# A change to a kernel

A Trainium2 kernel in raw Bass. Each change is traced through the code before it is run; then its result is given, and at the end why.

## The inputs

The reference program's inputs, by name, type and shape:

~~~text
x: float32 [4, 512, 512]
itok_BxS_13_99985: int32 [4, 512]
ctx_2048: float32 [4, 512, 512]
g_xattn: float32 [2]
g_ffn: float32 [2]
L0_ffn_shared_w1: float32 [2, 512, 352]
L0_ffn_shared_b1: float32 [2, 352]
L0_ffn_shared_w2: float32 [2, 352, 512]
L0_ffn_shared_b2: float32 [2, 512]
L0_ffn_routed_w1: float32 [16, 512, 352]
L0_ffn_routed_b1: float32 [16, 352]
L0_ffn_routed_w2: float32 [16, 352, 512]
L0_ffn_routed_b2: float32 [16, 512]
L0_ffn_centroids: float32 [16, 512]
L0_ffn_bias: float32 [16]
L1_xattn_Wq: float32 [512, 512]
L1_xattn_Wk: float32 [512, 512]
L1_xattn_Wv: float32 [512, 512]
L1_ffn_ln_gamma: float32 [512]
L1_ffn_ln_beta: float32 [512]
L1_ffn_spline_bases: float32 [64, 8, 16]
L1_ffn_spline_slopes: float32 [64, 8, 16]
L1_ffn_output_scale: float32 [64]
~~~

## The kernel

This version passes the check below. Parts that the changes do not touch are left out, as marked.

~~~python
import numpy as np
import concourse.bass as bass
from concourse import mybir
from contextlib import ExitStack
f32 = mybir.dt.float32
f16 = mybir.dt.float16
i32 = mybir.dt.int32
u32 = mybir.dt.uint32
ALU = mybir.AluOpType
ACT = mybir.ActivationFunctionType
AX = mybir.AxisListType
P = 128
BATCH, SEQ, D = 4, 512, 512
TOK = BATCH * SEQ
NT = TOK // P
KD = D // P
E1, RANGE1, TOP1 = 4, 25000 // 4, 3
FF, FB = 352, 3
FLAST = FF - 2 * P
NS, NR, KR = 2, 16, 4
NH, HD = 32, 16
GRID, NTILE, DSL, NCL = 16, 64, 8, 8
# ... lines 23 to 30 stand in the diff
    def __init__(self, half, parity):
        self.half, self.p = half, parity
        self.n = half * 2 + parity
    def back(self, k):
        q = self.p - k
        return It(self.half + (q // 2), q % 2)
# ... lines 37 to 39 left out
    def back(self, k):
        return Single(self.n - k)
class Sync:
    def __init__(self, nc):
        self.nc, self.sems, self.phase = nc, {}, 0
    def sem(self, name):
        if name not in self.sems:
            self.sems[name] = self.nc.alloc_semaphore(f"{name}_{self.phase}")
        return self.sems[name]
# ... lines 49 to 52 left out
    def done(self, ins, name):
        ins.then_inc(self.sem(name), 1)
    def moved(self, ins, name, it):
        ins.then_inc(self.sem(f"{name}{it.p}"), 16)
    def wait(self, eng, name, it, each=1):
        self.reach(eng, name, it, (it.n + 1) * each)
    def wait_moved(self, eng, name, it, each=1):
        self.reach(eng, f"{name}{it.p}", it, (it.half + 1) * (16 * each))
# ... lines 61 to 65 left out
    def static(self, eng):
        eng.sem_inc(self.sem("spare_" + eng_name(eng)), 1)
# ... lines 68 to 72 left out
    def start(self, it):
        if self.k and self.per is None:
            self.per = self.k
        assert self.per is None or self.k in (0, self.per)
        self.it, self.k = it, 0
# ... lines 78 to 86 left out
def pipeline(eng, n, stages, unroll=2):
# ... lines 88 to 112 left out
def build(nc, a, out):
    with ExitStack() as ctx:
        S = Sync(nc)
        def sb(mem, name, shape, dt=f32):
            return mem.enter_context(nc.sbuf_tensor("sb_" + name, shape, dt))
        def ps(mem, name, shape, dt=f32):
            return mem.enter_context(nc.psum_tensor("ps_" + name, shape, dt))
        def dram(name, shape, dt=f32):
# ... lines 121 to 131 stand in the diff
            "x2": dram("x2", (TOK, D)),
            "sign": dram("sign", (D,)),
        }
        K = {
            "ident": sb(ctx, "ident", [P, P], f16),
            "tri": sb(ctx, "tri", [P, P], f16),
            "ones": sb(ctx, "ones", [P, P], f16),
            "iota": sb(ctx, "iota", [P, 16]),
# ... lines 140 to 147 stand in the diff
            "iotan": sb(ctx, "iotan", [1, N2]),
        }
        with ExitStack() as mem:
            W, W1, W2 = KD * D, KD * FF, FB * D
# ... lines 152 to 162 left out
        for phase in (phase_routed, phase_queries):
            phase(nc, S, sb, ps, a, R, K)
# ... lines 165 to 171 stand in the diff
    cum = [sb(mem, tag + f"cum{i}", [P, e]) for i in range(2)]
# ... lines 173 to 196 left out
    if row is not None:
# ... lines 198 to 203 stand in the diff
    line(v.tensor_tensor(posi, pos, sp[:, :], ALU.subtract))
def phase_setup(nc, S, sb, ps, a, R, K, part):
    with ExitStack() as mem:
# ... lines 207 to 210 left out
        tot = sb(mem, "tot", [P, E1, NT])
        inc = [sb(mem, f"inc{i}", [P, E1, NT]) for i in range(2)]
# ... lines 213 to 219 stand in the diff
        pp = ps(mem, "pp", [P, 2, E1 * NT])
        W = KD * D
# ... lines 222 to 225 left out
        blk = mem.enter_context(nc.Block())
        @blk.sync
        def _(e):
# ... lines 229 to 231 left out
                e.dma_start(t[:, :], a["c_" + name]).then_inc(S.sem("su_consts"), 16)
# ... lines 233 to 244 stand in the diff
            line.start(It(0, 0))
            line(v.memset(zero[:, :], 0), "su_zero")
# ... lines 247 to 273 left out
                v.tensor_copy(toks[i][:, :], K["tok"][:, i:i + 1])
# ... lines 275 to 278 left out
        def _(e):
            e.wait_ge(S.sem("su_consts"), 16 * 6)
            e.wait_ge(S.sem("su_onehot"), 1)
            o = oh[:, :, :].rearrange("p e t -> p (e t)")
            e.matmul(pp[:, 0, :], K["tri"][:, :], o, start=True, stop=True)
            e.matmul(pp[:, 1, :], K["ones"][:, :], o, start=True, stop=True).then_inc(S.sem("su_count"), 1)
        @blk.scalar
        def _(e):
            e.wait_ge(S.sem("su_gates"), 16)
            e.activation(K["gate"][:, 0:4], g4[:, :], ACT.Tanh).then_inc(S.sem("su_tanh"), 1)
            e.wait_ge(S.sem("su_tanh"), 1)
            e.activation(K["gate"][:, 4:5], K["gate"][:, 0:1], ACT.Copy, scale=UNSCALE)
            e.activation(K["gate"][:, 5:6], K["gate"][:, 1:2], ACT.Copy, scale=1.0 / SA)
            e.activation(K["gate"][:, 6:7], K["gate"][:, 1:2], ACT.Copy, scale=UNSCALE)
            load_split(S, None, e, None, jobs, stage, "su")
# ... lines 294 to 300 stand in the diff
            e.wait_ge(S.sem("su_scatter"), 16 * NT)
def split_jobs(S, jobs, stage, tag):
    def load(e, n):
        src, hi, lo, cols = jobs[n]
        it = It(n // 2, n % 2)
# ... lines 306 to 308 left out
        src, hi, lo, cols = jobs[n]
        it = It(n // 2, n % 2)
# ... lines 311 to 313 left out
        src, hi, lo, cols = jobs[n]
        it = It(n // 2, n % 2)
# ... lines 316 to 333 left out
    line(v.tensor_scalar(T["xs"][it.p][:, :], x, T["mv"][:, 0:1], T["rs"][:, :], ALU.subtract, ALU.mult), tag + "xs")
def pool_rstd(e, S, T, K, tag, it):
    S.wait(e, tag + "var", it)
    S.done(e.tensor_tensor(T["rstd"][:, :], T["ve"][:, :], K["mhalf"][:, :], ALU.pow), tag + "rstd")
def transposes(e, dst, src, ident, n):
    for j in range(n):
        last = e.transpose(dst[:, j, :], src[:, j * P:(j + 1) * P], ident)
# ... lines 341 to 353 left out
def key_stages(nc, S, sb, ps, mem, R, K, part):
    W = KD * D
# ... lines 356 to 365 left out
        def store(it):
            S.wait(e, "kyvt", it)
            S.static(e)
            S.moved(e.dma_start(R["vst"][bass.ds(it.n, 1)].rearrange("a p c -> (a p) c"), vt[it.p][:, :]), "kyvout", it)
            S.wait(e, "kylo", it)
            S.static(e)
            S.moved(e.dma_start(R["kst"][bass.ds(it.n * P, P), :], kp[it.p][:, :]), "kykout", it)
# ... lines 373 to 395 left out
    def init(line, v):
        line(v.memset(vt[0][:, :], 1.0))
        line(v.memset(vt[1][:, :], 1.0), "ky_init")
# ... lines 399 to 430 left out
def phase_layer1(nc, S, sb, ps, a, R, K, part, shared):
    with ExitStack() as mem:
        ch, cl = part["ctx"]
        idx = [sb(mem, f"l1idx{i}", [P, 1], i32) for i in range(2)]
        x = [sb(mem, f"l1x{i}", [P, D]) for i in range(2)]
        T = {"st": sb(mem, "l1st", [P, 6]), "mv": sb(mem, "l1mv", [P, 2]), "ve": sb(mem, "l1ve", [P, 1]),
             "rstd": sb(mem, "l1rstd", [P, 1]), "rs": sb(mem, "l1rs", [P, 1]),
             "xs": [sb(mem, f"l1xs{i}", [P, D]) for i in range(2)]}
        xhl = [sb(mem, f"l1xhl{i}", [P, 2 * D], f16) for i in range(2)]
        xT = [sb(mem, f"l1xT{i}", [P, 2 * KD, P], f16) for i in range(2)]
# ... lines 441 to 446 left out
        pT = ps(mem, "l1pT", [P, 2 * KD, P], f16)
        pP = [ps(mem, f"l1pP{i}", [P, KD * P]) for i in range(2)]
        pY = ps(mem, "l1pY", [P, D])
        W = KD * D
        W1, W2 = KD * FF, FB * D
# ... lines 452 to 455 left out
        load, high_part, low_part = split_jobs(S, jobs, stage, "sh")
        keys = key_stages(nc, S, sb, ps, mem, R, K, part)
        blk = mem.enter_context(nc.Block())
        @blk.sync
        def _(e):
            def indices(it):
                S.wait_moved(e, "l1gather", it.back(2))
                S.static(e)
                S.moved(e.dma_start(idx[it.p][:, :], R["list1"][bass.ds(it.n * P, P), :]), "l1idx", it)
            def store(it):
                S.wait(e, "l1y", it)
                S.static(e)
                S.moved(e.dma_start(R["y1s"][bass.ds(it.n * P, P), :], y[it.p][:, :]), "l1store", it)
            pipeline(e, N1, [(indices, 0), (store, 6)] + keys["sync"](e) + spread_out(e, load, jobs, 1))
# ... lines 470 to 476 stand in the diff
                S.wait_moved(e, "l1idx", it)
                S.wait(e, "l1xs", it.back(2))
                S.static(e)
                S.moved(e.indirect_dma_start(
                    out=x[it.p][:, :], out_offset=None, in_=a["x"],
                    in_offset=bass.IndirectOffsetOnAxis(ap=idx[it.p][:, :], axis=0)), "l1gather", it)
            pipeline(e, N1, [(lambda it: pool_rstd(e, S, T, K, "l1", it), 1), (gather, 0)] + keys["gpsimd"](e))
        @blk.scalar
        def _(e):
            e.wait_ge(S.sem("ky_init"), 1)
            def yout(it):
                S.wait(e, "l1mm2", it)
                S.wait_moved(e, "l1store", it.back(2))
# ... lines 490 to 521 left out
                low(v.tensor_tensor(xhl[it.p][:, D:], T["xs"][it.p][:, :], xhl[it.p][:, 0:D], ALU.subtract), "l1xl")
# ... lines 523 to 527 left out
            def hidden(it):
                back.start(it)
                S.wait(v, "l1sq", it)
                S.wait(v, "l1hh", it.back(2))
                back(v.tensor_tensor(h[it.p][:, :], sg[it.p][:, :], sq[it.p][:, :], ALU.mult), "l1h")
                S.wait(v, "l1hh", it)
                back(v.tensor_tensor(hl[it.p][:, :], h[it.p][:, :], hh[it.p][:, :], ALU.subtract), "l1hl")
# ... lines 535 to 563 left out
def split_terms(first, second, blocks):
    return [(x, w, k) for k in range(blocks) for x, w in ((first[0], second[0]), (first[0], second[1]), (first[1], second[0]))]
def phase_shared(nc, S, sb, ps, a, R, K, shared):
    W1, W2 = KD * FF, FB * D
    with ExitStack() as mem:
        w1, w2, cen = shared["w1"], shared["w2"], shared["cen"]
        b1r = sb(mem, "shb1r", [P, NS * FB])
        b1 = sb(mem, "shb1", [P, NS * FB])
# ... lines 572 to 583 stand in the diff
        xhl = [sb(mem, f"shxhl{i}", [P, 2 * D], f16) for i in range(2)]
        xT = [sb(mem, f"shxT{i}", [P, 2 * KD, P], f16) for i in range(2)]
# ... lines 586 to 588 left out
        xo = [sb(mem, f"shxo{i}", [P, D]) for i in range(2)]
        sig = [sb(mem, f"shsig{i}", [P, NR]) for i in range(2)]
        sc = sb(mem, "shsc", [P, NR])
        top = sb(mem, "shtop", [P, 8])
# ... lines 593 to 595 left out
        m = [sb(mem, f"shm{i}", [P, NR], f16) for i in range(2)]
# ... lines 597 to 603 stand in the diff
        pH = [ps(mem, f"shpH{i}", [P, FB * P]) for i in range(NS)]
        pY = [ps(mem, f"shpY{i}", [P, D]) for i in range(2)]
        pR = ps(mem, "shpR", [P, NR])
        pC = ps(mem, "shpC", [P, 2, NR])
        blk = mem.enter_context(nc.Block())
        @blk.sync
        def _(e):
            e.dma_start(b1r[:, :], a["sb1"]).then_inc(S.sem("sh_small"), 16)
            e.dma_start(bias[:, :], bass.AP(a["bias"].tensor, 0, [[0, P], [1, NR]])).then_inc(S.sem("sh_small"), 16)
            def load(it):
# ... lines 614 to 616 left out
            def store_norm(it):
# ... lines 618 to 629 stand in the diff
        def _(e):
            def gather(it):
# ... lines 632 to 637 left out
                S.moved(e.indirect_dma_start(
                    out=y1[it.p][:, :], out_offset=None, in_=R["y1s"],
                    in_offset=bass.IndirectOffsetOnAxis(ap=pidx[it.p][:, :], axis=0)), "shgather", it)
# ... lines 641 to 654 stand in the diff
                S.wait(e, "shr1", it.back(2))
# ... lines 656 to 659 left out
            for p in range(2):
                S.wait_moved(e, "shscatter", It(NT // 2 - 1, p), KR)
# ... lines 662 to 692 left out
        def _(v):
# ... lines 694 to 701 left out
            stats, front, low, rt, back, last_, fin = (Line(S, v, f"shdve{i}") for i in range(7))
            def spread(it):
                stats.start(it)
                S.wait(v, "shx1", it)
                row_stats(stats, v, S, T, x1[it.p][:, :], "sh")
# ... lines 707 to 713 stand in the diff
                S.wait(v, "shxh", it)
                low(v.tensor_tensor(xhl[it.p][:, D:], T["xs"][it.p][:, :], xhl[it.p][:, 0:D], ALU.subtract), "shxl")
            def choose(it):
# ... lines 717 to 726 left out
                with nc.allow_low_precision(reason="sums of at most one one"):
                    rt(v.tensor_reduce(m[it.p][:, :], oh[it.p][:, :, :].rearrange("p k e -> p e k"), AX.X, ALU.add), "shm")
# ... lines 729 to 736 stand in the diff
                last_(v.tensor_tensor(pos[:, :], pC[:, 0, :], base[:, :], ALU.add))
# ... lines 738 to 745 stand in the diff
                S.wait(v, "shhh", it)
                S.wait(v, "shdown", it.back(2))
                back(v.tensor_tensor(hl[it.p][:, :, :], h[it.p][:, :, :], hh[it.p][:, :, :], ALU.subtract), "shhl")
            def finish(it):
# ... lines 750 to 757 stand in the diff
            tail = Line(S, v, "shtail")
            tail.start(It(0, 0))
# ... lines 760 to 766 stand in the diff
                S.wait(e, "shxT", it)
                S.wait(e, "shsig", it.back(1))
                xs = (xT[it.p][:, 0:KD, :], xT[it.p][:, KD:, :])
                terms = split_terms(xs, cen, KD)
# ... lines 771 to 787 left out
            def down(it):
                S.wait(e, "shhl", it)
                S.wait(e, "shxo", it.back(2))
# ... lines 791 to 802 left out
def phase_routed(nc, S, sb, ps, a, R, K):
    W1, W2 = KD * FF, FB * D
    EW = 2 * (W1 + W2)
    NP = 4
# ... lines 807 to 834 stand in the diff
                at = expert(n)[1]
                S.wait(e, "rohi", it.back(2), 2)
                S.moved(e.dma_start(raw[:, bass.ds(at, W1)], a["rw1"][bass.ds(n, 1)].rearrange("e p c -> (e p) c")), "roraw", it)
                S.moved(e.dma_start(raw[:, bass.ds(at + W1, W2)], a["rw2"][bass.ds(n, 1)].rearrange("e p c -> (e p) c")), "roraw", it)
            def small(it):
                for j, (src, cols, at, _, _) in enumerate(pieces):
                    n = (it.n - direct) * 2 * NP + j
# ... lines 842 to 881 stand in the diff
                S.wait(e, "rolo", it.back(2), 2)
# ... lines 883 to 886 left out
            def small(it):
                for j, (src, cols, at, o, _) in enumerate(pieces):
# ... lines 889 to 891 left out
                        e.wait_ge(S.sem("rolo"), 2 * (it.n - 1))
# ... lines 893 to 934 stand in the diff
                    v.wait_ge(S.sem("rohi"), it.n * 2 + i + 1)
                    S.done(v.scalar_tensor_tensor(wt[:, bass.ds(to + o + cols, cols)], raw[:, bass.ds(at + x, cols)], SW,
                                                  wt[:, bass.ds(to + o, cols)], ALU.mult, ALU.subtract), "rolo")
            def small(it):
                for j, (src, cols, at, o, half) in enumerate(pieces):
                    v.wait_ge(S.sem("roph"), (it.n - direct) * 2 * NP + j + 1)
                    o = it.n * EW + o
# ... lines 942 to 1001 stand in the diff
             "xs": [sb(mem, f"quxs{i}", [P, D]) for i in range(2)]}
        xhl = [sb(mem, f"quxhl{i}", [P, 2 * D], f16) for i in range(2)]
        xT = [sb(mem, f"quxT{i}", [P, 2 * KD, P], f16) for i in range(2)]
# ... lines 1005 to 1009 left out
        pT = [ps(mem, f"qupT{i}", [P, 2 * KD, P], f16) for i in range(2)]
        pQ = [ps(mem, f"qupQ{i}", [P, D]) for i in range(2)]
        jobs = [(a["wqT"], wq[0][:, :], wq[1][:, :], W)]
        blk = mem.enter_context(nc.Block())
        @blk.sync
        def _(e):
            load_split(S, e, None, None, jobs, stage, "qw")
# ... lines 1017 to 1023 stand in the diff
                S.moved(e.dma_start(R["x2"][bass.ds(it.n * P, P), :], x2[it.p][:, :]), "quxout", it)
            def store(it):
                S.wait(e, "qulo", it)
                S.static(e)
                S.moved(e.dma_start(R["qst"][bass.ds(it.n * P, P), :], qp[it.p][:, :]), "ququt", it)
            pipeline(e, NT, [(load, 0), (store_x, 1), (store, 6)])
            for p in range(2):
                S.wait_moved(e, "quxout", It(NT // 2 - 1, p))
# ... lines 1032 to 1053 stand in the diff
            def high(it):
# ... lines 1055 to 1074 left out
        def _(v):
            load_split(S, None, None, v, jobs, stage, "qw")
# ... lines 1077 to 1089 stand in the diff
                row_stats(stats, v, S, T, x2[it.p][:, :], "qu")
# ... lines 1091 to 1125 left out
def phase_attention(nc, S, sb, ps, a, R, K, out):
    G = NH // 4
    NG = BATCH * G
    with ExitStack() as keep:
        o = sb(keep, "o", [P, NT * D])
        ident = sb(keep, "ident32", [P, P])
        oh = sb(keep, "laoh", [P, NT * NTILE])
        xs = sb(keep, "laxs", [P, NT * DSL])
        lo, hi = sb(keep, "lalo", [P, NT]), sb(keep, "lahi", [P, NT])
        kept = (oh, xs, lo, hi)
        with ExitStack() as mem:
# ... lines 1137 to 1148 left out
            def _(e):
                e.dma_start(ident[:, :], a["c_ident32"]).then_inc(S.sem("at_ident"), 16)
# ... lines 1151 to 1204 left out
            def _(e):
                pipeline(e, NG, choice["gpsimd"](e))
# ... lines 1207 to 1245 left out
    oh, xs, lo, hi = kept
# ... lines 1247 to 1252 left out
    xin = sb(mem, "laxin", [P, D])
# ... lines 1254 to 1326 left out
            one(v.scalar_tensor_tensor(x3[:, :], o[:, bass.ds(t.n * D, D)], K["gate"][:, 2:3], xin[:, :],
                                       ALU.mult, ALU.add), "lax3")
# ... lines 1329 to 1334 left out
            two(v.scalar_tensor_tensor(o[:, bass.ds(t.n * D, D)], z[:, :], K["gate"][:, 3:4], x3[:, :], ALU.mult, ALU.add))
# ... lines 1336 to 1364 left out
def phase_last(nc, S, sb, ps, a, R, K, o, ident, kept, out):
    BIG = 1e30
    oh, xs, lo, hi = kept
    with ExitStack() as mem:
# ... lines 1369 to 1388 left out
        pH = [ps(mem, f"lapH{i}", [P, 1024], f16)[:, 0:P] for i in range(2)]
        pT = [[ps(mem, f"lapT{i}{j}", [P, 512]) for j in range(2)] for i in range(2)]
        blk = mem.enter_context(nc.Block())
        TG = DSL * GRID
# ... lines 1393 to 1404 left out
        def _(e):
            e.wait_ge(S.sem("ladelta"), 1)
            finish(e, 1)
        @blk.sync
        def _(e):
# ... lines 1410 to 1413 left out
            def store(it):
                e.wait_ge(S.sem(f"lares{it.p}"), it.half + 1)
                S.static(e)
                S.moved(e.dma_start(out[bass.ds(it.n * P, P), :], o[:, bass.ds(it.n * D, D)]), "laout", it)
            pipeline(e, NT, [(store, 0)])
            for p in range(2):
                S.wait_moved(e, "laout", It(NT // 2 - 1, p))
        @blk.scalar
        def _(e):
            def turn(it):
                S.wait(e, "laH", it)
                S.wait(e, "laT", it.back(2))
                S.done(e.activation(ohT[it.p][:, :], pH[it.p], ACT.Copy), "laohT")
            pipeline(e, NT // 2, [(turn, 0)])
# ... lines 1428 to 1478 left out
            tail(v.tensor_scalar(osc[:, :], osc[:, :], K["gate"][:, 3:4], None, ALU.mult))
# ... lines 1480 to 1483 left out
        def _(e):
            for i in range(2):
                e.wait_ge(S.sem(f"laext{i}"), 1)
                e.transpose(pE[:, i, :], ext[i][:, :], ident[:, :]).then_inc(S.sem("laE"), 1)
            for i in range(2):
                e.wait_ge(S.sem("lacol1"), 1)
                e.transpose(pB[:, i, :], colb[i][:, :], ident[0:NTILE, 0:NTILE]).then_inc(S.sem("laB"), 1)
# ... lines 1491 to 1496 left out
            def look(it):
                S.wait(e, "laohT", it)
                S.wait(e, "lapick", it.back(2))
                for j in range(2):
                    r = slice(NTILE * j, NTILE * j + NTILE)
                    last = e.matmul(pT[it.p][j][:, 0:2 * TG + 1], ohT[it.p][r, :], tab[r, :], start=True, stop=True)
                S.done(last, "laT")
            pipeline(e, NT // 2, [(turn, 0), (look, 1)])
def layout(x, itok, ctx, gx, gf, sw1, sb1, sw2, sb2, rw1, rb1, rw2, rb2, cen, bias, wq, wk, wv,
           gamma, beta, bases, slopes, oscale):
    def rows(w):
        w = w.reshape(w.shape[:-2] + (w.shape[-2] // P, P, w.shape[-1]))
        return np.ascontiguousarray(np.swapaxes(w, -3, -2)).reshape(w.shape[:-3] + (P, -1))
    def second(w, b):
        z = np.zeros(w.shape[:-2] + (FB * P - FF - 1, w.shape[-1]), w.dtype)
        return rows(np.concatenate([w, b[..., None, :], z], axis=-2))
    def column(b):
        z = np.zeros(b.shape[:-1] + (FB * P - FF,), b.dtype)
        b = np.concatenate([b, z], axis=-1)
        return np.ascontiguousarray(b.reshape(-1, P).T)
# ... lines 1517 to 1519 left out
    return {
        "x": x.reshape(TOK, D),
        "ids": np.ascontiguousarray(itok.reshape(NT, P).T),
# ... lines 1523 to 1529 stand in the diff
        "gamma": gamma.reshape(1, D), "beta": beta.reshape(1, D),
# ... lines 1531 to 1534 left out
        "c_tri": (rowi[:, None] < rowi[None, :]).astype(np.float16),
# ... lines 1536 to 1541 stand in the diff
    import concourse.bacc as bacc
# ... lines 1543 to 1557 left out
~~~

## The check

Each version is built for the chip and then run in the instruction-level simulator with its race detector on. The run must end, and the outputs must be finite and agree with the reference within bounds. A version can fail by a data race, a semaphore race, a deadlock, NaN or inf, wrong values, a read of memory that it has not written, or a refusal by the build. The simulator fills memory that was never written with NaN and refuses most reads of bytes that still belong to an earlier tile.

## Change 1, to the kernel above

~~~diff
--- before.py
+++ after.py
@@ -23,8 +23,10 @@
 EPS = 1e-5
 EPS_RMS = 1e-6
 CAP = TOK
-N1 = NT + E1
-N2 = NT * KR + NR
+N1 = NT + E1 - 1
+N2 = NT * KR + NR - 1
+LIST2 = NR * CAP + (N2 + 1) * P
+ROWS = TOK + P
 SA, SW = 16.0, 64.0
 UNSCALE = 1.0 / (SA * SW)
 class It:
@@ -121,11 +123,11 @@
             return nc.dram_tensor(name, shape, dt).ap()
         R = {
             "list1": dram("list1", (N1 * P, 1), i32),
-            "list2": dram("list2", (NR * CAP + N2 * P, 1), i32),
+            "list2": dram("list2", (LIST2, 2), i32),
             "y1s": dram("y1s", (N1 * P, D)),
-            "xn2": dram("xn2", (TOK, 2 * D), f16),
-            "x2a": dram("x2a", (TOK, D)),
-            "ys": dram("ys", (N2 * P, D)),
+            "xn2": dram("xn2", (ROWS, 2 * D), f16),
+            "x2a": dram("x2a", (ROWS, D)),
+            "x2b": dram("x2b", (ROWS, D)),
             "kst": dram("kst", (TOK, 4 * D), f16),
             "vst": dram("vst", (NT, P, NH * (HD + 1))),
             "qst": dram("qst", (TOK, 4 * D), f16),
@@ -140,8 +142,6 @@
             "tok": sb(ctx, "tok", [P, NT], i32),
             "gate": sb(ctx, "gate", [P, 8]),
             "pos1": sb(ctx, "pos1", [P, NT], i32),
-            "pos2": sb(ctx, "pos2", [P, NT * KR], i32),
-            "g2f": sb(ctx, "g2f", [P, NT * KR]),
             "tab1": sb(ctx, "tab1", [1, N1], i32),
             "tab2": sb(ctx, "tab2", [1, 2, N2], i32),
             "mhalf": sb(ctx, "mhalf", [P, 1]),
@@ -165,7 +165,7 @@
             S.clear()
         phase_attention(nc, S, sb, ps, a, R, K, out)
 def make_table(line, v, mem, sb, tag, e, n, count, K, expert, row, pos, posi):
-    cols = pos.shape[1]
+    cols = pos.shape[1] if posi is not None else 1
     gt = sb(mem, tag + "gt", [P, e, 16])
     lim = sb(mem, tag + "lim", [P, 16])
     nt = sb(mem, tag + "nt", [P, e])
@@ -198,6 +198,8 @@
         line(v.tensor_tensor(ge[:, :, :], ge[:, :, :], bcast(skip[0:1, 0:1], [(0, n), (1, e)]), ALU.mult))
         line(v.tensor_reduce(st[:, :], ge[:, :, :], AX.X, ALU.add))
         line(v.scalar_tensor_tensor(row, K["iotan"][0:1, 0:n], float(P), st[:, :], ALU.mult, ALU.add))
+    if posi is None:
+        return
     line(v.tensor_tensor(gp[:, :, :], bcast(pos, [(1, cols), (0, e)]), bcast(end[:, 0:1], [(0, cols), (1, e)]), ALU.is_ge))
     line(v.tensor_tensor(gp[:, :, :], gp[:, :, :], bcast(skip[:, 0:1], [(0, cols), (1, e)]), ALU.mult))
     line(v.tensor_reduce(sp[:, :], gp[:, :, :], AX.X, ALU.add))
@@ -213,7 +215,7 @@
         pos = sb(mem, "pos", [P, E1, NT])
         sel = sb(mem, "sel", [P, E1, NT])
         posf = sb(mem, "posf", [P, NT])
-        zero = sb(mem, "zero", [P, (NR * CAP + N2 * P) // P], i32)
+        zero = sb(mem, "zero", [P, D], i32)
         posb = [sb(mem, f"posb{i}", [P, 1], i32) for i in range(NT)]
         toks = [sb(mem, f"toks{i}", [P, 1], i32) for i in range(NT)]
         g4 = sb(mem, "g4", [P, 4])
@@ -233,12 +235,15 @@
             e.dma_start(ids[:, :], a["ids"]).then_inc(S.sem("su_ids"), 16)
             e.dma_start(g4[:, :], bass.AP(a["gates"].tensor, 0, [[0, P], [1, 4]])).then_inc(S.sem("su_gates"), 16)
             e.wait_ge(S.sem("su_zero"), 1)
-            for name in ("list1", "list2"):
-                rows = R[name].shape[0]
-                e.dma_start(R[name].rearrange("(p c) o -> p (c o)", p=P), zero[:, 0:rows // P])\
-                    .then_inc(S.sem("su_list0"), 16)
+            e.dma_start(R["list1"].rearrange("(p c) o -> p (c o)", p=P), zero[:, 0:N1]).then_inc(S.sem("su_list0"), 16)
+            e.dma_start(R["list2"].rearrange("(p c) o -> p (c o)", p=P), a["c_list2"]).then_inc(S.sem("su_list2"), 16)
+            for name in ("x2a", "x2b"):
+                e.dma_start(R[name][TOK:, :], zero[:, :].bitcast(f32)).then_inc(S.sem("su_dummy"), 16)
+            e.dma_start(R["xn2"][TOK:, :], zero[:, :].bitcast(f16)).then_inc(S.sem("su_dummy"), 16)
             load_split(S, e, None, None, jobs, stage, "su")
-            e.wait_ge(S.sem("su_list0"), 32)
+            e.wait_ge(S.sem("su_list0"), 16)
+            e.wait_ge(S.sem("su_list2"), 16)
+            e.wait_ge(S.sem("su_dummy"), 48)
         @blk.vector
         def _(v):
             line = Line(S, v, "su_dve")
@@ -294,7 +299,7 @@
         @blk.gpsimd
         def _(e):
             e.wait_ge(S.sem("su_pos"), 1)
-            e.wait_ge(S.sem("su_list0"), 32)
+            e.wait_ge(S.sem("su_list0"), 16)
             for i in range(NT):
                 e.indirect_dma_start(out=R["list1"], out_offset=bass.IndirectOffsetOnAxis(ap=posb[i][:, :], axis=0),
                                      in_=toks[i][:, :], in_offset=None).then_inc(S.sem("su_scatter"), 16)
@@ -470,7 +475,7 @@
             for p in range(2):
                 S.wait_moved(e, "kyvout", It(NT // 2 - 1, p))
                 S.wait_moved(e, "kykout", It(NT // 2 - 1, p))
-                S.wait_moved(e, "l1store", It(N1 // 2 - 1, p))
+                S.wait_moved(e, "l1store", It((N1 - 1 - p) // 2, p))
         @blk.gpsimd
         def _(e):
             def gather(it):
@@ -572,12 +577,12 @@
         bias = sb(mem, "shbias", [P, NR])
         base = sb(mem, "shbase", [P, NR])
         pidx = [sb(mem, f"shpidx{i}", [P, 1], i32) for i in range(2)]
-        tokb = [sb(mem, f"shtok{i}", [P, 1], i32) for i in range(2)]
+        entry = [sb(mem, f"shentry{i}", [P, KR, 2], i32) for i in range(2)]
         posb = [sb(mem, f"shposb{i}", [P, KR], i32) for i in range(2)]
         xin = [sb(mem, f"shxin{i}", [P, D]) for i in range(2)]
         y1 = [sb(mem, f"shy1{i}", [P, D]) for i in range(2)]
         x1 = [sb(mem, f"shx1{i}", [P, D]) for i in range(2)]
-        r1 = sb(mem, "shr1", [P, NT * D])
+        r1 = [sb(mem, f"shr1{i}", [P, D]) for i in range(2)]
         T = {"st": sb(mem, "shst", [P, 6]), "mv": sb(mem, "shmv", [P, 2]), "ve": sb(mem, "shve", [P, 1]),
              "rstd": sb(mem, "shrstd", [P, 1]), "rs": sb(mem, "shrs", [P, 1]),
              "xs": [sb(mem, f"shxs{i}", [P, D]) for i in range(2)]}
@@ -597,7 +602,6 @@
         pos = sb(mem, "shpos", [P, NR])
         pk = sb(mem, "shpk", [P, KR, NR])
         pf = sb(mem, "shpf", [P, KR])
-        pos2f = sb(mem, "shpos2f", [P, NT * KR])
         gs = sb(mem, "shgs", [P, 1])
         gr = sb(mem, "shgr", [P, 1])
         pT = [ps(mem, f"shpT{i}", [P, 2 * KD, P], f16) for i in range(2)]
@@ -618,12 +622,17 @@
                 S.wait(e, "shxl", it)
                 S.static(e)
                 S.moved(e.dma_start(R["xn2"][bass.ds(it.n * P, P), :], xhl[it.p][:, :]), "shxnout", it)
+            def store_residual(it):
+                S.wait(e, "shr1", it)
+                S.static(e)
+                S.moved(e.dma_start(R["x2b"][bass.ds(it.n * P, P), :], r1[it.p][:, :]), "shr1out", it)
             def store(it):
                 S.wait(e, "shxo", it)
                 S.static(e)
                 S.moved(e.dma_start(R["x2a"][bass.ds(it.n * P, P), :], xo[it.p][:, :]), "shstore", it)
-            pipeline(e, NT, [(load, 0), (store_norm, 2), (store, 6)])
+            pipeline(e, NT, [(load, 0), (store_norm, 2), (store_residual, 2), (store, 6)])
             for p in range(2):
+                S.wait_moved(e, "shr1out", It(NT // 2 - 1, p))
                 S.wait_moved(e, "shstore", It(NT // 2 - 1, p))
                 S.wait_moved(e, "shxnout", It(NT // 2 - 1, p))
         @blk.gpsimd
@@ -641,14 +650,14 @@
             def scatter(it):
                 S.wait_moved(e, "shscatter", it.back(2), KR)
                 S.static(e)
-                S.done(e.tensor_copy(tokb[it.p][:, :], K["tok"][:, bass.ds(it.n, 1)]), "shtokb")
+                S.done(e.tensor_copy(entry[it.p][:, :, 0], K["tok"][:, bass.ds(it.n, 1)].to_broadcast((P, KR))), "shtokb")
                 S.wait(e, "shtokb", it)
                 S.wait(e, "shposb", it)
                 S.static(e)
                 for k in range(KR):
                     S.moved(e.indirect_dma_start(
                         out=R["list2"], out_offset=bass.IndirectOffsetOnAxis(ap=posb[it.p][:, k:k + 1], axis=0),
-                        in_=tokb[it.p][:, :], in_offset=None), "shscatter", it)
+                        in_=entry[it.p][:, k, :], in_offset=None), "shscatter", it)
             def first_residual(it):
                 S.wait_moved(e, "shgather", it)
                 S.wait_moved(e, "shxin", it)
@@ -707,7 +716,8 @@
             def norm(it):
                 front.start(it)
                 normed(front, v, S, T, x1[it.p][:, :], "sh", it)
-                front(v.scalar_tensor_tensor(r1[:, bass.ds(it.n * D, D)], T["xs"][it.p][:, :], K["gate"][:, 5:6],
+                S.wait_moved(v, "shr1out", it.back(2))
+                front(v.scalar_tensor_tensor(r1[it.p][:, :], T["xs"][it.p][:, :], K["gate"][:, 5:6],
                                              x1[it.p][:, :], ALU.mult, ALU.add), "shr1")
             def parts(it):
                 low.start(it)
@@ -729,8 +739,9 @@
                 rt(v.tensor_reduce(gs[:, :], top[:, 0:KR], AX.X, ALU.add))
                 rt(v.tensor_scalar(gs[:, :], gs[:, :], 1e-8, None, ALU.max))
                 rt(v.reciprocal(gr[:, :], gs[:, :]))
-                rt(v.tensor_scalar(K["g2f"][:, bass.ds(it.n * KR, KR)], top[:, 0:KR],
-                                   gr[:, :], K["gate"][:, 1:2], ALU.mult, ALU.mult))
+                S.wait_moved(v, "shscatter", it.back(2), KR)
+                rt(v.tensor_scalar(entry[it.p][:, :, 1].bitcast(f32), top[:, 0:KR],
+                                   gr[:, :], K["gate"][:, 6:7], ALU.mult, ALU.mult))
             def place(it):
                 last_.start(it)
                 S.wait(v, "shcount", it)
@@ -738,8 +749,6 @@
                 last_(v.tensor_tensor(base[:, :], pC[:, 1, :], base[:, :], ALU.add), "shbase")
                 last_(v.tensor_tensor(pk[:, :, :], oh[it.p][:, :, :], bcast(pos[:, 0:1], [(0, KR), (1, NR)]), ALU.mult))
                 last_(v.tensor_reduce(pf[:, :], pk[:, :, :], AX.X, ALU.add))
-                last_(v.tensor_copy(pos2f[:, bass.ds(it.n * KR, KR)], pf[:, :]))
-                S.wait_moved(v, "shscatter", it.back(2), KR)
                 last_(v.tensor_copy(posb[it.p][:, :], pf[:, :]), "shposb")
             def hidden(it):
                 back.start(it)
@@ -750,8 +759,7 @@
                 fin.start(it)
                 S.wait(v, "shdown", it)
                 S.wait_moved(v, "shstore", it.back(2))
-                fin(v.scalar_tensor_tensor(xo[it.p][:, :], pY[it.p][:, :], K["gate"][:, 6:7], r1[:, bass.ds(it.n * D, D)],
-                                           ALU.mult, ALU.add), "shxo")
+                fin(v.tensor_scalar(xo[it.p][:, :], pY[it.p][:, :], K["gate"][:, 6:7], None, ALU.mult), "shxo")
             pipeline(v, NT, [(spread, 2), (finish, 6), (norm, 2), (place, 5), (parts, 2),
                              (choose, 4), (hidden, 4)])
             v.wait_ge(S.sem("shbase"), NT)
@@ -760,7 +768,7 @@
             cnt = sb(mem, "shcnt", [P, NR])
             tail(v.scalar_tensor_tensor(cnt[:, :], K["iota"][:, :], -float(CAP), base[:, :], ALU.mult, ALU.add))
             make_table(tail, v, mem, sb, "t2", NR, N2, cnt[:, :], K, K["tab2"][0:1, 0, :], K["tab2"][0:1, 1, :],
-                       pos2f[:, :], K["pos2"][:, :])
+                       None, None)
         @blk.tensor
         def _(e):
             def up(it):
@@ -807,28 +815,26 @@
     with ExitStack() as mem:
         wt = sb(mem, "rowt", [P, NR * EW], f16)
         raw = wt[:, :].bitcast(f32)
-        b1 = sb(mem, "rob1", [P, FF])
+        b1 = sb(mem, "rob1", [P, NR * FB])
         piece = [sb(mem, f"ropiece{i}", [P, W2 // NP]) for i in range(2)]
-        last_row = R["list2"].shape[0] - P
         direct = NR - 2
         pieces = [("rw1", W1 // NP, c, c, W1) for c in range(0, W1, W1 // NP)]
         pieces += [("rw2", W2 // NP, c, 2 * W1 + c, W2) for c in range(0, W2, W2 // NP)]
-        idx = [sb(mem, f"roidx{i}", [P, 1], i32) for i in range(2)]
+        entry = sb(mem, "roentry", [P, N2, 2], i32)
         xg = [sb(mem, f"roxg{i}", [P, 2 * D], f16) for i in range(2)]
         xT = [sb(mem, f"roxT{i}", [P, 2 * KD, P], f16) for i in range(2)]
-        h = sb(mem, "roh", [P, FF + 1])
-        hhl = [sb(mem, f"rohhl{i}", [P, 2, FF + 2], f16) for i in range(2)]
-        hT = sb(mem, "rohT", [P, 2 * FB, P], f16)
-        y = sb(mem, "roy", [P, D])
+        h = sb(mem, "roh", [P, FB * P])
+        hhl = [sb(mem, f"rohhl{i}", [P, 2, FB * P], f16) for i in range(2)]
+        y = [sb(mem, f"roy{i}", [P, D]) for i in range(2)]
         pT = [ps(mem, f"ropT{i}", [P, 2 * KD, P], f16) for i in range(2)]
-        pH = [ps(mem, f"ropH{i}", [P, FF]) for i in range(2)]
-        pUw = ps(mem, "ropU", [P, FB * P])
-        pU = pUw[:, :].bitcast(f16).rearrange("p (b n) -> p b n", n=P)
+        pH = [ps(mem, f"ropH{i}", [P, FB * P]) for i in range(2)]
         pY = [ps(mem, f"ropY{i}", [P, D]) for i in range(2)]
         halves = ((0, 0, W1), (2 * W1, W1, W2))
         blk = mem.enter_context(nc.Block())
         def expert(n):
             return n * EW, (n + 2) * (EW // 2)
+        def look(e, it):
+            return e.value_load(K["tab2"][0:1, 0, bass.ds(it.n, 1)], min_val=0, max_val=NR - 1)
         @blk.sync
         def _(e):
             def weights(n, it):
@@ -842,40 +848,41 @@
                     if n >= 2:
                         e.wait_ge(S.sem("ropl"), n - 1)
                     e.dma_start(piece[j % 2][:, 0:cols], a[src][it.n][:, at:at + cols]).then_inc(S.sem(f"ropiece{j % 2}"), 16)
-            def indices(it):
-                row = e.value_load(K["tab2"][0:1, 1, bass.ds(it.n, 1)], min_val=0, max_val=last_row)
+            def entries(it):
+                row = e.value_load(K["tab2"][0:1, 1, bass.ds(it.n, 1)], min_val=0, max_val=LIST2 - P)
                 S.wait_moved(e, "rogather", it.back(2))
                 S.static(e)
-                S.moved(e.dma_start(idx[it.p][:, :], R["list2"][bass.ds(row, P), :]), "roidx", it)
-            def store(it):
-                S.wait(e, "roy", it)
-                S.static(e)
-                S.moved(e.dma_start(R["ys"][bass.ds(it.n * P, P), :], y[:, :]), "rostore", it)
-            def bias(it):
-                ex = e.value_load(K["tab2"][0:1, 0, bass.ds(it.n, 1)], min_val=0, max_val=NR - 1)
-                S.wait(e, "robias", it.back(1))
-                S.static(e)
-                e.dma_start(b1[:, :], a["rb1"][bass.ds(ex, 1), :].to_broadcast((P, FF))).then_inc(S.sem("rob1"), 16)
-            ahead = 1
+                S.moved(e.dma_start(entry[:, bass.ds(it.n, 1), :].rearrange("p n c -> p (n c)"), R["list2"][bass.ds(row, P), :]),
+                        "roentry", it)
+            e.dma_start(b1[:, :], a["rb1"]).then_inc(S.sem("rob1"), 16)
             weights(0, It(0, 0))
-            for n in range(1, ahead):
-                weights(n, It(n // 2, n % 2))
-            pipeline(e, N2, [(bias, 3), (indices, 0), (store, 6),
-                             (lambda it: weights(it.n, it), -ahead, ahead, direct), (small, 0, direct, NR)])
+            pipeline(e, N2, [(entries, 0), (lambda it: weights(it.n, it), -1, 1, direct), (small, 0, direct, NR)])
+        @blk.gpsimd
+        def _(e):
+            for n in range(N2 + 4):
+                if n < N2:
+                    it = It(n // 2, n % 2)
+                    S.wait_moved(e, "roentry", it)
+                    S.wait(e, "roT", it.back(2))
+                    S.moved(e.indirect_dma_start(
+                        out=xg[it.p][:, :], out_offset=None, in_=R["xn2"],
+                        in_offset=bass.IndirectOffsetOnAxis(ap=entry[:, n, 0:1], axis=0)), "rogather", it)
+                if n >= 4:
+                    it = It((n - 4) // 2, n % 2)
+                    S.wait(e, "roy", it)
+                    S.wait_moved(e, "roadd", it.back(2))
+                    S.moved(e.indirect_dma_start(
+                        out=R["x2b" if it.p else "x2a"],
+                        out_offset=bass.IndirectOffsetOnAxis(ap=entry[:, n - 4, 0:1], axis=0),
+                        in_=y[it.p][:, :], in_offset=None, compute_op=ALU.add), "roadd", it)
             for p in range(2):
-                S.wait_moved(e, "rostore", It(N2 // 2 - 1, p))
-        @blk.gpsimd
-        def _(e):
-            def gather(it):
-                S.wait_moved(e, "roidx", it)
-                S.wait(e, "roT", it.back(2))
-                S.static(e)
-                S.moved(e.indirect_dma_start(
-                    out=xg[it.p][:, :], out_offset=None, in_=R["xn2"],
-                    in_offset=bass.IndirectOffsetOnAxis(ap=idx[it.p][:, :], axis=0)), "rogather", it)
-            pipeline(e, N2, [(gather, 0)])
+                S.wait_moved(e, "roadd", It((N2 - 1 - p) // 2, p))
         @blk.scalar
         def _(e):
+            ex = {}
+            e.wait_ge(S.sem("rob1"), 16)
+            S.done(e.activation(b1[:, :], b1[:, :], ACT.Copy, scale=SA), "rob1s")
+            e.wait_ge(S.sem("rob1s"), 1)
             e.wait_ge(S.sem("ro_init"), 1)
             def high(it):
                 S.wait_moved(e, "roraw", it, 2)
@@ -893,42 +900,38 @@
                     S.done(e.activation(wt[:, it.n * EW + o:it.n * EW + o + cols], piece[j % 2][:, 0:cols], ACT.Copy, scale=SW), "roph")
             def yout(it):
                 S.wait(e, "rodown", it)
-                S.wait_moved(e, "rostore", it.back(1))
-                S.done(e.activation(y[:, :], pY[it.p][:, :], ACT.Copy, scale=UNSCALE), "roy")
+                S.wait_moved(e, "roadd", it.back(2))
+                gate = entry[:, bass.ds(it.n, 1), 1].bitcast(f32)
+                S.done(e.activation(y[it.p][:, :], pY[it.p][:, :], ACT.Copy, scale=gate), "roy")
+            def choose(it):
+                ex["bias"] = look(e, it)
             def hidden(it):
-                S.wait(e, "robias", it)
-                S.done(e.activation(h[:, 0:FF], h[:, 0:FF], ACT.Relu, scale=SA), "roh")
+                S.wait(e, "roup", it)
+                S.wait(e, "rohl", it.back(1))
+                S.static(e)
+                for f in range(FB):
+                    n = FLAST if f == FB - 1 else P
+                    last = e.activation(h[0:n, f * P:(f + 1) * P], pH[it.p][0:n, f * P:(f + 1) * P], ACT.Relu,
+                                        bias=b1[0:n, bass.ds(ex["bias"] * FB + f, 1)], scale=UNSCALE * SA)
+                S.done(last, "roh")
                 S.wait(e, "roh", it)
-                S.wait(e, "roU", it.back(2))
-                S.done(e.activation(hhl[it.p][:, 0, 0:FF + 1], h[:, :], ACT.Copy), "rohh")
-            pipeline(e, N2, [(yout, 6), (hidden, 3), (high, 0, 0, direct), (small, 0, direct, NR)])
+                S.wait(e, "rodown", it.back(2))
+                S.done(e.activation(hhl[it.p][:, 0, :], h[:, :], ACT.Copy), "rohh")
+            pipeline(e, N2, [(choose, 3), (hidden, 3), (yout, 4), (high, 0, 0, direct), (small, 0, direct, NR)])
         @blk.vector
         def _(v):
             init = Line(S, v, "roinit")
             init.start(It(0, 0))
-            init(v.memset(h[:, FF:], SA))
-            init(v.memset(pUw[:, :], 0.0), "ro_init")
-            mid, pre, back, last = (Line(S, v, f"rodve{i}") for i in range(4))
+            init(v.memset(h[:, :], 0.0))
+            init(v.memset(h[FLAST:FLAST + 1, 2 * P:], SA), "ro_init")
             def evacuate(it):
-                mid.start(it)
                 S.wait(v, "roT", it)
                 S.wait(v, "roup", it.back(2))
-                mid(v.tensor_copy(xT[it.p][:, :, :], pT[it.p][:, :, :]), "roxT")
-            def hidden(it):
-                pre.start(it)
-                S.wait(v, "roup", it)
-                S.wait(v, "rohl", it.back(1))
-                v.wait_ge(S.sem("rob1"), (it.n + 1) * 16)
-                pre(v.scalar_tensor_tensor(h[:, 0:FF], pH[it.p][:, :], UNSCALE, b1[:, :], ALU.mult, ALU.add), "robias")
+                S.done(v.tensor_copy(xT[it.p][:, :, :], pT[it.p][:, :, :]), "roxT")
             def parts(it):
-                back.start(it)
                 S.wait(v, "rohh", it)
-                back(v.tensor_tensor(hhl[it.p][:, 1, 0:FF + 1], h[:, :], hhl[it.p][:, 0, 0:FF + 1], ALU.subtract), "rohl")
-            def turned(it):
-                last.start(it)
-                S.wait(v, "roU", it)
-                S.wait(v, "rodown", it.back(1))
-                last(v.tensor_copy(hT[:, :, :], pU[:, :, :]), "rohT")
+                S.wait(v, "rodown", it.back(2))
+                S.done(v.tensor_tensor(hhl[it.p][:, 1, :], h[:, :], hhl[it.p][:, 0, :], ALU.subtract), "rohl")
             def low(it):
                 to, at = expert(it.n)
                 for i, (o, x, cols) in enumerate(halves):
@@ -942,60 +945,52 @@
                     last = v.scalar_tensor_tensor(wt[:, o + half:o + half + cols], piece[j % 2][:, 0:cols], SW,
                                                   wt[:, o:o + cols], ALU.mult, ALU.subtract)
                     S.done(last, "ropl")
-            pipeline(v, N2, [(evacuate, 2), (hidden, 3), (turned, 4), (parts, 3), (low, 0, 0, direct), (small, 0, direct, NR)])
+            pipeline(v, N2, [(evacuate, 2), (parts, 3), (low, 0, 0, direct), (small, 0, direct, NR)])
         @blk.tensor
         def _(e):
             ex = {}
-            def look(it):
-                for name, tile in (("up", it), ("down", it.back(2))):
+            def choose(it):
+                for name, tile in (("up", it), ("down", it.back(1))):
                     if not isinstance(tile.n, int) or 0 <= tile.n < N2:
-                        ex[name] = e.value_load(K["tab2"][0:1, 0, bass.ds(tile.n, 1)], min_val=0, max_val=NR - 1)
+                        ex[name] = look(e, tile)
             def ready(it):
                 S.wait(e, "rolo", it, 2)
             def small_ready(it):
                 e.wait_ge(S.sem("ropl"), 2 * NP * (it.n - direct + 1))
             def up(it):
                 S.wait(e, "roxT", it)
-                S.wait(e, "robias", it.back(2))
+                S.wait(e, "roh", it.back(2))
                 xs = (xT[it.p][:, 0:KD, :], xT[it.p][:, KD:, :])
-                terms = split_terms(xs, (0, W1), KD)
-                for j, (x, w, k) in enumerate(terms):
-                    last = e.matmul(pH[it.p][:, :], x[:, k, :], wt[:, bass.ds(ex["up"] * EW + (w + k * FF), FF)],
-                                    start=j == 0, stop=j == len(terms) - 1)
+                for f in range(FB):
+                    n = FLAST if f == FB - 1 else P
+                    terms = split_terms((0, W1), xs, KD)
+                    for j, (w, x, k) in enumerate(terms):
+                        last = e.matmul(pH[it.p][0:n, f * P:(f + 1) * P],
+                                        wt[:, bass.ds(ex["up"] * EW + (w + k * FF + f * P), n)], x[:, k, :],
+                                        start=j == 0, stop=j == len(terms) - 1)
                 S.done(last, "roup")
-            def turn_hidden(it):
-                S.wait(e, "rohl", it)
-                S.wait(e, "rohT", it.back(1))
-                for i in range(2):
-                    for f in range(FB):
-                        n = FLAST + 1 if f == FB - 1 else P
-                        last = e.transpose(pU[0:n, i * FB + f, :], hhl[it.p][:, i, f * P:f * P + n], K["ident"][:, :])
-                S.done(last, "roU")
             def turn(it):
                 S.wait_moved(e, "rogather", it)
                 S.wait(e, "roxT", it.back(2))
                 S.done(transposes(e, pT[it.p], xg[it.p], K["ident"][:, :], 2 * KD), "roT")
             def down(it):
-                S.wait(e, "rohT", it)
+                S.wait(e, "rohl", it)
                 S.wait(e, "roy", it.back(2))
-                terms = split_terms((0, FB), (0, W2), FB)
+                terms = split_terms((0, 1), (0, W2), FB)
                 for j, (x, w, k) in enumerate(terms):
                     n = FLAST + 1 if k == FB - 1 else P
-                    last = e.matmul(pY[it.p][:, :], hT[0:n, x + k, :],
+                    last = e.matmul(pY[it.p][:, :], hhl[it.p][0:n, x, k * P:(k + 1) * P],
                                     wt[0:n, bass.ds(ex["down"] * EW + (2 * W1 + w + k * D), D)],
                                     start=j == 0, stop=j == len(terms) - 1)
                 S.done(last, "rodown")
-            pipeline(e, N2, [(look, 3, 0, N2 + 2), (turn, 2), (ready, 3, 0, direct), (small_ready, 3, direct, NR), (up, 3),
-                             (turn_hidden, 4), (down, 5)],
-                     unroll=4)
+            pipeline(e, N2, [(turn, 2), (choose, 3, 0, N2 + 1), (ready, 3, 0, direct), (small_ready, 3, direct, NR),
+                             (up, 3), (down, 4)], unroll=4)
 def phase_queries(nc, S, sb, ps, a, R, K):
     W = KD * D
     with ExitStack() as mem:
         wq = [sb(mem, f"quw{i}", [P, W], f16) for i in range(2)]
         stage = [sb(mem, f"qustage{i}", [P, W]) for i in range(2)]
-        pidx = [sb(mem, f"qupidx{i}", [P, KR], i32) for i in range(2)]
-        xin = [sb(mem, f"quxin{i}", [P, D]) for i in range(2)]
-        yg = [sb(mem, f"quyg{i}", [P, KR, D]) for i in range(2)]
+        xin = [sb(mem, f"quxin{i}", [P, 2, D]) for i in range(2)]
         x2 = [sb(mem, f"qux2{i}", [P, D]) for i in range(2)]
         T = {"st": sb(mem, "qust", [P, 6]), "mv": sb(mem, "qumv", [P, 2]), "ve": sb(mem, "quve", [P, 1]),
              "rstd": sb(mem, "qurstd", [P, 1]), "rs": sb(mem, "qurs", [P, 1]),
@@ -1017,7 +1012,8 @@
             def load(it):
                 S.wait(e, "qux2", it.back(2))
                 S.static(e)
-                S.moved(e.dma_start(xin[it.p][:, :], R["x2a"][bass.ds(it.n * P, P), :]), "quxin", it)
+                for i, name in enumerate(("x2a", "x2b")):
+                    S.moved(e.dma_start(xin[it.p][:, i, :], R[name][bass.ds(it.n * P, P), :]), "quxin", it)
             def store_x(it):
                 S.wait(e, "qux2", it)
                 S.static(e)
@@ -1032,22 +1028,11 @@
                 S.wait_moved(e, "ququt", It(NT // 2 - 1, p))
         @blk.gpsimd
         def _(e):
-            def gather(it):
-                S.wait_moved(e, "qugather", it.back(2), KR)
-                S.wait(e, "qux2", it.back(2))
-                S.static(e)
-                S.done(e.tensor_copy(pidx[it.p][:, :], K["pos2"][:, bass.ds(it.n * KR, KR)]), "qupidx")
-                S.wait(e, "qupidx", it)
-                S.static(e)
-                for k in range(KR):
-                    S.moved(e.indirect_dma_start(
-                        out=yg[it.p][:, k, :], out_offset=None, in_=R["ys"],
-                        in_offset=bass.IndirectOffsetOnAxis(ap=pidx[it.p][:, k:k + 1], axis=0)), "qugather", it)
             def low(it):
                 S.wait(e, "quxh", it)
                 S.static(e)
                 S.done(e.tensor_tensor(xhl[it.p][:, D:], T["xs"][it.p][:, :], xhl[it.p][:, 0:D], ALU.subtract), "quxl")
-            pipeline(e, NT, [(lambda it: pool_rstd(e, S, T, K, "qu", it), 2), (gather, 0), (low, 2)])
+            pipeline(e, NT, [(lambda it: pool_rstd(e, S, T, K, "qu", it), 2), (low, 2)])
         @blk.scalar
         def _(e):
             load_split(S, None, e, None, jobs, stage, "qw")
@@ -1077,13 +1062,9 @@
             sum_, stats, front, heads0, heads1, heads2 = (Line(S, v, f"qudve{i}") for i in range(6))
             def combine(it):
                 sum_.start(it)
-                S.wait_moved(v, "qugather", it, KR)
-                S.wait_moved(v, "quxin", it)
+                S.wait_moved(v, "quxin", it, 2)
                 S.wait_moved(v, "quxout", it.back(2))
-                for k in range(KR):
-                    sum_(v.scalar_tensor_tensor(x2[it.p][:, :], yg[it.p][:, k, :], K["g2f"][:, bass.ds(it.n * KR + k, 1)],
-                                                (xin if k == 0 else x2)[it.p][:, :], ALU.mult, ALU.add),
-                         "qux2" if k == KR - 1 else None)
+                sum_(v.tensor_tensor(x2[it.p][:, :], xin[it.p][:, 0, :], xin[it.p][:, 1, :], ALU.add), "qux2")
             def spread(it):
                 stats.start(it)
                 S.wait(v, "qux2", it)
@@ -1523,7 +1504,7 @@
         "gates": np.concatenate([gx[0:1], gf[0:1], gx[1:2], gf[1:2]]),
         "ctxT": rows(np.ascontiguousarray(ctx.transpose(0, 2, 1))),
         "sw1": rows(sw1), "sb1": column(sb1), "sw2": second(sw2, sb2),
-        "rw1": rows(rw1), "rb1": rb1, "rw2": second(rw2, rb2),
+        "rw1": rows(rw1), "rb1": column(rb1), "rw2": second(rw2, rb2),
         "cenT": rows(np.ascontiguousarray(cen.T)), "bias": bias.reshape(1, NR),
         "wqT": rows(np.ascontiguousarray(wq.T)), "wkT": rows(np.ascontiguousarray(wkh.T)),
         "wvT": rows(np.ascontiguousarray(wvh.T)),
@@ -1536,6 +1517,7 @@
         "c_ones": np.ones((P, P), np.float16),
         "c_iota": np.tile(np.arange(16, dtype=np.float32), (P, 1)),
         "c_tok": (np.arange(NT)[None, :] * P + rowi[:, None]).astype(np.int32),
+        "c_list2": np.stack([TOK + np.arange(LIST2) % P, np.zeros(LIST2)], axis=1).astype(np.int32).reshape(P, -1),
         "c_iotan": np.arange(N2, dtype=np.float32)[None, :],
     }
 def kernel(**inputs):
~~~

### Trace

1. The diff, in order.
- N1 is 19 and N2 is 79, both odd. LIST2 = 32768 + 80·128 = 43008, ROWS = 2176.
- DRAM: `list2` becomes (43008, 2), `xn2` and `x2a` gain 128 rows, `x2b` is new, `ys` goes. `pos2` and `g2f` go.
- `make_table` may return early.
- Setup: `zero` is [P, 512], with semaphores `su_list2` and `su_dummy`.
- Layer 1: tail wait for an odd N1.
- Shared: `entry` pairs, two-slot `r1`, `shr1out`, gate written in `choose`, `pos2f` gone.
- Routed: `entry` holds all tiles, hidden is computed transposed, `y` has two slots, accumulating scatters `roadd`, and `pU`, `hT` and several Lines go.
- Queries: two loads on `quxin`, one add. Layout: `rb1` by column, `c_list2`.

2. Are 19 and 79 tiles enough? The sum of ceilings is at most (2048 + 4·127)/128 = 19.97, so 19, and (8192 + 16·127)/128 = 79.87, so 79. For N1 the tail gives n = 18 (p=0, half 9) and n = 17 (p=1, half 8). For N2 it gives 78 and 77. The body of `pipeline` is left out, so its handling of an odd count cannot be checked.

3. Setup sizes. `list1` is 2432 rows, 19 per partition, matching `zero[:, 0:N1]`. `list2` is 672 ints per partition, and `c_list2` reshapes 86016 ints to 128 × 672. `zero` viewed as f16 is 1024 columns, the width of `xn2`. Three DMAs share `su_dummy`, but the wait is for all 48. The first scatter into `list2` is in a later block, after `su_list2` was waited on.

4. Can one accumulating scatter name a row twice? The Trainium skill's DMA page says duplicates in one DMA lose addends. Each tile starts at a multiple of 128. Its real tokens are distinct within an expert, and fillers are TOK + i % 128, distinct over 128 aligned rows. An unused tile carries on past counted rows; with T = 64 and n = 78 the row is 32768 + 14·128 = 34560, below 42880 and all filler. Filler gates are zero bits, and the dummy rows of `xn2`, `x2a` and `x2b` are zeroed. This closes.

5. Shared entries. The scatter reads both columns but waits only on `shtokb` and `shposb`. Who orders the gate column? It is written in `choose(it)` at slot it+4; `shposb` comes from `place(it)` at slot it+5 on the same engine. Is a later Vector increment enough? The PSUM page states that the Vector queue is strict FIFO and engine increments fire on completion. The setup also hands `toks[i]`, written by a bare `v.tensor_copy`, to GpSimd behind one `su_pos`. Closed on that.

6. Reuse of `entry` and `posb`. `choose(it)` waits for all four scatters of it−2 before writing, and `place(it)` follows it, so the removed wait in `place` is covered. GpSimd waits likewise before column 0. The two writers touch alternate 4-byte words, disjoint bytes. Cycle? `choose(5)` at slot 9 needs scatter(3), which needs `place(3)` at slot 8. The stage offset of `scatter` is left out.

7. `r1`: `norm(it)` waits for `shr1out` of it−2. The store of tile 3 is in sync slot 5, behind `shxl` of tile 3 (vector slot 5); `norm(5)` is in slot 7. No cycle. The block ends with waits on both parities.

8. Routed, GpSimd loop, n = 0..82. Trip 0 waits for `roentry0` 16 and gathers. Trip 4 gathers tile 4 and adds tile 0 to `x2a` after `roy` 1. Trip 6 adds tile 2, after `roadd0` reaches 16. Trip 82 adds tile 78 to `x2a`. Even tiles use `x2a`, odd ones `x2b`; each waits for the previous one on that tensor, so no two accumulates overlap. The DMA page's warning about accumulates beside other accesses is met: shared stores were waited on earlier, and queries load after the final `roadd` waits.

9. Counts in flight. `roentry` n+2 is issued after `rogather` n, which followed the full wait on `roentry` n. Gather n follows `roT` n−2, which followed gather n−2. No increment can fill another's wait. `quxin` gets 32 per tile and is waited on with each=2.

10. Hidden path. `up` writes pH[0:n, f·128..] in three groups, one finished before the next starts, so clearing bits in the bank harms no open sum. pH is 1536 B, within one bank. `up` waits for `roh` of n−2, the last reader. ACT forms relu(pH·UNSCALE·SA + b1·SA), with bias column ex·3+f of 48, scaled once and waited on by `rob1s`. Row 96 of block 2 holds SA, which meets the bias row 352 = 2·128+96 of `second`. `h` is reused after `rohl` n−1, `hhl` after `rodown` n−2. Rows 97 on are zeroed and unused by `down`, which takes 97. The three activations increment only at the last, in FIFO order.

11. Output. `y` = pY · gate, the gate already holding UNSCALE through column 6; it is an SBUF [P, 1] scale. `yout` waits for `roadd` n−2, and `down` waits for `roy` n−2. The ACT read of `entry` is ordered through roentry, gather, `roT`, `roup` and `rodown`.

12. Indices in `choose` on TensorE: at slot s, `up` takes s−3 and `down` takes s−4 = back(1). The range N2+1 reaches 79, where `up` is guarded and `down` is 78.

13. Deadlock? `yout(10)` needs `roadd` 8, issued in trip 12 after gather 12, which needs `roT` 10, from PE slot 12; `down(10)` is slot 14. Sync's `small(14)` sits after `entries(14)` and needs ACT slot 14, which holds `yout(10)`: only entries up to 12 are needed. No cycle.

14. Space in routed, bytes per partition. Before: 1408+3072+8+4096+4096+1412+2832+1536+2048 = 20508. After: 192+3072+632+4096+4096+1536+3072+4096 = 20792, while `pos2` and `g2f` free 512 for the whole kernel. The total shrinks. PSUM uses six banks.

15. Nothing printed fails. The riskiest access is the accumulating scatter, closed by `S.wait_moved(e, "roadd", it.back(2))` with the parity-split tensor and the distinct fillers of `c_list2`. What remains is the left-out `pipeline` body with odd counts, and the interleaved columns of `entry`. The forecast is a pass.

Verdict before the run: it passes the check (chance of passing: 77 in 100).

### Result

The version passed the check. It also gave the right result on a Trainium2 chip.

## Why change 1 passed

A near version failed with a semaphore race:

~~~text
SemaphoreRace: SP (I-6377) increments semaphore 102:roentry0_3 from 16 to 32 and is not ordered after Pool (I-6642)'s wait for it >= 16, which can be met by SP (I-6323) (incremented it to 16) and also by this update: on hardware the wait may pass after either.
~~~

From that version to this one:

~~~diff
--- before.py
+++ after.py
@@ -851,4 +851,6 @@
             def entries(it):
                 row = e.value_load(K["tab2"][0:1, 1, bass.ds(it.n, 1)], min_val=0, max_val=LIST2 - P)
+                S.wait_moved(e, "rogather", it.back(2))
+                S.static(e)
                 S.moved(e.dma_start(entry[:, bass.ds(it.n, 1), :].rearrange("p n c -> p (n c)"), R["list2"][bass.ds(row, P), :]),
                         "roentry", it)
~~~

`entry` in the routed phase has its own pair of columns for each of the 79 tiles, so `entries` needs no wait to protect its bytes. Its completion semaphores are still shared: tiles of one parity use one `roentry` semaphore, 16 per tile. That is where the near version breaks.

The line that keeps it right is `S.wait_moved(e, "rogather", it.back(2))`. For tile 2 it waits for `rogather0` at 16. Gather 0 is issued by Pool only after `S.wait_moved(e, "roentry", it)` has passed at 16, so the load that takes `roentry0` from 16 to 32 comes after that wait.

The near version lacks this wait and the `S.static(e)` beside it. SP can then issue the loads of tiles 0 and 2 with no wait between them that follows Pool's wait for load 0 or the increments of load 0. The message names SP I-6323 (to 16), SP I-6377 (16 to 32) and Pool I-6642 waiting for 16. From the counts these are likely loads 0 and 2 and the wait of gather 0.

The message gives the rule: an update that could also meet a wait must be ordered after it, or after the increments that the wait counted. The Trainium skill's page "DMA: Bandwidth & Descriptors" says why it matters: engines finish separately, and two DMAs in flight on one semaphore can fill the count early. Gather 0 could then read unloaded indices. The near version on a chip: not run.

The trace in hindsight. The forecast was right. Step 9 decided it: "roentry n+2 is issued after rogather n, which followed the full wait on roentry n" is the ordering whose absence the near version reports. Step 15 named the accumulating scatter as the riskiest access instead; step 8 had closed that one.



Steps 2 and 15 left odd counts in the unseen `pipeline` body open, and step 6 the offset of `scatter`. Step 5 leaned on Vector FIFO order and on the setup's `su_pos`, whose increment is left out. The pass settles these doubts for the checker. The correct chip run supports them but does not prove the order of the gate column on every run.

To carry over. When a reused buffer becomes one slot per tile but its DMA semaphores stay shared by parity, check that each load is still issued after the consumer's wait for the previous load on that semaphore, or after that load's increments. Distinct destination bytes do not replace that ordering.
